# A change to a kernel

A Trainium2 kernel in raw Bass. Each change is traced through the code before it is run; then its result is given, and at the end why.

## The kernel

This version passes the check below. Parts that the changes do not touch are left out, as marked.

~~~python
# ... lines 1 to 8 stand in the diff
    ALU = mybir.AluOpType
# ... lines 10 to 32 stand in the diff
    HC = H // 2
# ... lines 34 to 40 stand in the diff
    U = 4
# ... lines 42 to 50 stand in the diff
    queue = nc.dram_tensor("queue", [(E + 1) * REGION, ROW], fp32).ap()
    ctx = ExitStack()
    with ctx:
        def sb(name, shape, dt=fp32):
            return ctx.enter_context(nc.sbuf_tensor(name, shape, dt))
        def sem(name):
            return ctx.enter_context(nc.semaphore(name))
        bank = [ctx.enter_context(nc.psum_tensor(f"bank{i}", [P, 512], fp32)) for i in range(8)]
        ident = sb("ident", [P, P])
        identb = sb("identb", [TT, TT], bf16)
        mask = sb("mask", [TT, HB * TT], bf16)
        tri = sb("tri", [TT, TT], bf16)
        onesb = sb("onesb", [TT, P], bf16)
        mhalf = sb("mhalf", [P, 1])
        iota8 = sb("iota8", [P, E])
        idtab = sb("idtab", [P, NT])
        tokens = sb("tokens", [P, 2 * E * F])
        XHI, XLO, XHL, XH1 = range(4)
        xparts = tokens[:, 0:4 * NPAD].rearrange("p (n t) -> p n t", n=4)
        xp = tokens[:, :].bitcast(fp32r)[:, 0:4 * NPAD].rearrange("p (n t) -> p n t", n=4)
        w1ah = tokens[:, :].bitcast(fp32r)[:, 0:E * F]
        w1bh = tokens[:, :].bitcast(fp32r)[:, E * F:2 * E * F]
        assert 4 * NPAD <= 2 * E * F
# ... lines 74 to 88 stand in the diff
        w2s = sb("w2s", [P, E, KH, D])
        assert 4 * 3 * HD <= E * KH * D
        b2s = sb("b2s", [P, E, D])
        slot0 = sb("slot0", [P, E])
# ... lines 93 to 286 stand in the diff
                def link(ins):
# ... lines 288 to 410 stand in the diff
                return cb.enter_context(nc.sbuf_tensor(name, shape, dt))
            def semb(name):
                return cb.enter_context(nc.semaphore(name))
            xs = sbb("xs", [P, 4, W2T], fp32r)
            qk = sbb("qk", [P, HC, 2, W2T])
            vs = [sbb(f"vs{j}", [TT, H, DH]) for j in range(2)]
            pr = [sbb(f"pr{j}", [TT, H, TT]) for j in range(2)]
            mx = [sbb(f"mx{j}", [TT, H]) for j in range(2)]
# ... lines 419 to 464 left out
            settled = {e.engine: semb(f"settled{n}") for n, e in enumerate((nc.vector, nc.gpsimd))}
# ... lines 466 to 481 left out
            def _(sp):
                def load_hb(i, j, rows=TT):
                    sp.wait_ge(h2_done, i * 2 + (j + 1))
                    sp.dma_start(hb[j][0:rows, :], resid_rows[bass.ds(i * W2T + j * TT, rows), :]).then_inc(hb_in[j], 16)
                def store_h2(i, j, rows=TT):
                    sp.wait_ge(h2_done, i * 2 + (j + 3))
                    sp.dma_start(acc[bass.ds(i * W2T + j * TT, rows), :], h2[j][0:rows, :]).then_inc(acc_w[j], 16)
                for j in range(2):
                    sp.sem_inc(acc_w[j], 1)
# ... lines 491 to 499 stand in the diff
                with sp.Fori(0, NIT - 2) as i:
                    for j in range(2):
                        store_h2(i, j)
                        load_hb(i + 1, j)
                store_h2(NIT - 2, 0)
                load_hb(NIT - 1, 0)
                store_h2(NIT - 2, 1)
                load_hb(NIT - 1, 1, LAST)
                sp.wait_ge(b1_w, 32)
                sp.wait_ge(hib_done, E)
                sp.dma_start(w1b[D1:D1 + 2, :, :].rearrange("a e f -> a (e f)"), b1_split[:, :]).then_inc(b1_in, 16)
# ... lines 511 to 513 left out
                sp.dma_start(queue[E * REGION:E * REGION + P, :], padrow[:, :]).then_inc(pad_w, 16)
# ... lines 515 to 521 left out
                for j in range(2):
                    sp.wait_ge(scat[j], 32 * NIT)
# ... lines 524 to 526 left out
                for j in range(2):
                    sp.wait_ge(acc_w[j], 16 * NIT + 1)
            @block.gpsimd
            def _(pool):
                def copy_tokens(i):
                    nc.gpsimd.tensor_copy(xs[:, :, :], xp[:, :, bass.ds(i * W2T, W2T)]).then_inc(xs_ready, 1)
                def rstd(i, j):
                    pool.wait_ge(mvb_done, i * 2 + (j + 1))
                    settle(pool)
                    nc.gpsimd.tensor_scalar(veb[j][:, :], mvb[j][:, 1:2], EPS, None, ALU.add).then_inc(pool_linkb, 1)
                    pool.wait_ge(pool_linkb, i * 2 + (j + 1))
                    nc.gpsimd.tensor_tensor(rsb[j][:, :], veb[j][:, :], mhalf[0:TT, :], ALU.pow).then_inc(rsb_done, 1)
# ... lines 539 to 542 left out
                def row_copies(i, j):
# ... lines 544 to 546 left out
                    for k in range(2):
                        last = nc.gpsimd.tensor_copy(xr[j][k][:, D + 1:D + 2], idtab[0:TT, bass.ds(i * 2 + j, 1)])
                    last.then_inc(row_done, 1)
# ... lines 550 to 602 left out
            def _(act):
# ... lines 604 to 613 left out
                def probs(i, j):
                    act.wait_ge(sub_done, i * 2 + (j + 2))
                    nc.scalar.activation(pr[j][:, :, :], pr[j][:, :, :], ACT.Exp, scale=DH ** -0.5).then_inc(exp_done, 1)
# ... lines 617 to 620 left out
                def x2_out(i, k, j):
                    act.wait_ge(full[7], turn(i, TAIL_JOBS, k))
                    nc.scalar.copy(x2t0[j][:, :], bank[7][:, 0:TT])
                    nc.scalar.copy(x2t1[j][0:D1, :], bank[7][0:D1, TT:2 * TT]).then_inc(free[7], 1)
# ... lines 625 to 627 left out
                def high_b(e):
                    nc.scalar.copy(w1bh[:, e * F:(e + 1) * F], w1b[:, e, :]).then_inc(hib_done, 1)
                def high_a(e):
                    nc.scalar.copy(w1ah[:, e * F:(e + 1) * F], w1a[:, e, :]).then_inc(hia_done, 1)
# ... lines 632 to 664 left out
                    act.sem_inc(free[b], 1)
                for n in range(HC):
                    qk_out(0, n)
                body(0, tail=False)
                with act.Fori(1, NIT - 1) as i:
                    body(i)
# ... lines 671 to 677 stand in the diff
                        high_a(0)
                    else:
                        for e in range(1, 5):
                            high_a(e)
                body(NIT - 1, fill=lambda i, n: high_b(n), then=then)
                x2_out(NIT - 1, 1, 0)
# ... lines 684 to 696 left out
            def _(dve):
# ... lines 698 to 707 left out
                def sub_max(i, j):
                    dve.wait_ge(scored, i * 2 + (j + 1))
                    for g in range(NG):
                        sv = bank[2 + g][0:TT, 0:HB * TT].rearrange("q (h k) -> q h k", h=HB)
                        last = nc.vector.reduce_max(mx[j][:, g * HB:(g + 1) * HB], sv, AX.X)
                    link_att(i, last)
                    for g in range(NG):
                        sv = bank[2 + g][0:TT, 0:HB * TT].rearrange("q (h k) -> q h k", h=HB)
                        mb = mx[j][:, g * HB:(g + 1) * HB].rearrange("q (h o) -> q h o", o=1).to_broadcast([TT, HB, TT])
                        last = nc.vector.tensor_tensor(pr[j][:, g * HB:(g + 1) * HB, :], sv, mb, ALU.subtract)
                    last.then_inc(sub_done, 1)
                def norm_probs(i, j):
# ... lines 720 to 722 left out
                    nc.vector.tensor_tensor(pr[j][:, :, :], pr[j][:, :, :],
                                            rinv[j][:, :].rearrange("q (h o) -> q h o", o=1).to_broadcast([TT, H, TT]),
                                            ALU.mult).then_inc(p_done, 1)
                def o_out(i, b, k, j):
# ... lines 727 to 729 left out
                    nc.vector.tensor_tensor(h2[j][:, :], bank[b][0:TT, 0:D], hb[j][:, :], ALU.add).then_inc(free[b], 1)
# ... lines 731 to 741 left out
                def route(i, k, j):
# ... lines 743 to 750 left out
                    for n in range(2):
                        last = nc.vector.tensor_scalar(msk[j][:, n, :], iota8[0:TT, :], ixf[j][:, n:n + 1], None, ALU.is_equal)
                    link_tail(i, last)
                    nc.vector.tensor_tensor(mskb[j][:, :], msk[j][:, 0, :], msk[j][:, 1, :], ALU.add).then_inc(mask_done, 1)
                def slots(i, k, j):
# ... lines 756 to 758 left out
                    for n in range(2):
                        last = nc.vector.tensor_tensor_reduce(out=s8[j][:, 1 + n, :], in0=msk[j][:, n, :], in1=s8[j][:, 0, :],
# ... lines 761 to 812 left out
                def link(ins):
                    count["tables"] += 1
                    ins.then_inc(link_b, 1)
                    dve.wait_ge(link_b, count["tables"])
# ... lines 817 to 873 left out
            def _(pe):
# ... lines 875 to 877 left out
                def mm_parts(o, w, x, x_stationary):
                    steps = ((WHI, XHI, P), (WLO, XHI, P), (WHI, XLO, P), (WHH, XHL, P), (WL1, XH1, D1 + 2))
                    for n, (wn, xn_, rows) in enumerate(steps):
                        pair = (w(wn, rows), x(xn_, rows))
                        last = mm(o, *(pair[::-1] if x_stationary else pair), start=(n == 0), stop=(n == len(steps) - 1))
# ... lines 883 to 1021 left out
        with ExitStack() as cc:
# ... lines 1023 to 1046 left out
            def _(sp):
# ... lines 1048 to 1058 left out
            def _(pool):
# ... lines 1060 to 1071 left out
            def _(act):
                def step(i, u):
                    t = i * U + u
                    act.wait_ge(h_full, t + 1)
                    for n in range(2):
                        last = nc.scalar.activation(hid[:, n * F // 2:(n + 1) * F // 2],
# ... lines 1078 to 1104 left out
            def _(dve):
# ... lines 1106 to 1150 left out
            def _(pe):
                mm = nc.tensor.matmul
                w2_f = w2s[:, :, :, :].rearrange("p e k d -> p (e k d)")
                def transpose_rows(i, u):
# ... lines 1155 to 1158 left out
                    nc.tensor.transpose(bank[0][0:D1, P:2 * P], xq[u][:, P:D], ident[:, :]).then_inc(xt_full, 1)
                def up(i, u, e):
# ... lines 1161 to 1163 left out
                    for n in range(2):
                        o = bank[1 + 2 * (u % 2) + n][:, 0:F // 2]
                        cols = bass.ds(e * F + n * F // 2, F // 2)
# ... lines 1167 to 1170 left out
                        last = mm(o, xh1[v][:, :], w1bl[:, cols], start=False, stop=True)
                    last.then_inc(h_full, 1)
                def transpose_hidden(i, u):
                    t = i * U + u
                    pe.wait_ge(gelu_done, t + 2)
                    for k in range(KH):
                        last = nc.tensor.transpose(bank[5 + k // 4][:, (k % 4) * P:(k % 4 + 1) * P],
                                                   hid[:, k * P:(k + 1) * P], ident[:, :])
                        if k in (3, KH - 1):
                            last.then_inc(ht_full, 1)
                def down(i, u, e):
# ... lines 1182 to 1185 left out
                    for k in range(KH):
                        last = mm(bank[7][:, 0:D], hidt[:, k, :], w2_f[:, bass.ds(e * (KH * D) + k * D, D)],
                                  start=(k == 0), stop=(k == KH - 1))
                    last.then_inc(y_full, 1)
                def expert(t):
                    return pe.value_load(exptab[0:1, bass.ds(t, 1)], min_val=0, max_val=E - 1)
                def body(i, more=True):
                    for u in range(U):
# ... lines 1194 to 1198 left out
                        if u < U - 1:
                            up(i, u + 1, expert(i * U + u + 1))
                        elif more:
                            up(i + 1, 0, expert((i + 1) * U))
                        down(i, u, expert(i * U + u))
                transpose_rows(0, 0)
                up(0, 0, expert(0))
                transpose_rows(0, 1)
                pe.wait_ge(ld_w2, 16)
# ... lines 1208 to 1229 stand in the diff
~~~

## The check

Each version is built for the chip and then run in the instruction-level simulator with its race detector on. The run must end, and the outputs must be finite and agree with the reference within bounds. A version can fail by a data race, a semaphore race, a deadlock, NaN or inf, wrong values, a read of memory that it has not written, or a refusal by the build. The simulator fills memory that was never written with NaN and refuses most reads of bytes that still belong to an earlier tile.

## Change 1, to the kernel above

~~~diff
--- before.py
+++ after.py
@@ -1,8 +1,8 @@
 import concourse.bass as bass
 from concourse import mybir
 from contextlib import ExitStack
-def vit_tower_kernel(nc, x, cls_tok, tok_w, tok_b, w_q, b_q, w_k, b_k, w_v, b_v, w_o, b_o,
-                     gate_w, gate_b, w1, b1, w2, b2, out):
+def vit_tower_kernel(nc, xt, row_bias, bo_rows, tok_wt, w_qkv, b_qkv, w_o, gate_w, gate_b,
+                     w1, b1, w2, b2, ident_in, out, NI, T, H):
     fp32, bf16 = mybir.dt.float32, mybir.dt.bfloat16
     fp32r = mybir.dt.float32r
     i32, u32 = mybir.dt.int32, mybir.dt.uint32
@@ -10,23 +10,15 @@
     ACT = mybir.ActivationFunctionType
     AX = mybir.AxisListType
     P = 128
-    NI, C, IMG, _ = x.shape
-    D, F_IN = tok_w.shape
-    KER = 16
-    STEP = IMG // KER
-    T = STEP * STEP + 1
-    H, _, DH = w_q.shape
-    HD = H * DH
-    E, _, F = w1.shape
+    NIT, P, KF, W2T = xt.shape
+    D = row_bias.shape[1]
+    HD = w_qkv.shape[1] // 3
+    DH = HD // H
+    E, F = b1.shape
     D1 = D - P
-    KF = F_IN // P
-    ROWS_A = P // NI
-    GROUPS = STEP // ROWS_A
-    TILES_A = GROUPS * STEP
     G3 = 3
     TT = G3 * T
     NT = -(-NI // G3)
-    NIT = NT // 2
     NTOK = NI * T
     NPAD = NT * TT
     LAST = NTOK - (NT - 1) * TT
@@ -34,7 +26,6 @@
     HB = 4
     NG = H // HB
     KH = F // P
-    W2T = 2 * TT
     ROW = D + 2
     REGION = NTOK + P
     NTILE = (2 * NTOK - E) // P + E
@@ -42,9 +33,8 @@
     EPS = 1e-5
     CAUSAL = -1e5 * DH ** 0.5
     FAR = -1e30
-    assert NTILE % U == 0 and NT % 2 == 0 and ROWS_A * NI == P
-    resid = nc.dram_tensor("resid", [NI, T, D], fp32).ap()
-    resid_rows = resid.rearrange("b t d -> (b t) d")
+    assert NTILE % U == 0 and NT == 2 * NIT and W2T == 2 * TT and NT % 2 == 0
+    resid_rows = nc.dram_tensor("resid", [NPAD, D], fp32).ap()
     acc = out
     bqkv_split = nc.dram_tensor("bqkv_split", [2, 3 * HD], fp32).ap()
     b1_split = nc.dram_tensor("b1_split", [2, E * F], fp32).ap()
@@ -74,15 +64,16 @@
         wo = sb("wo", [P, HC, D])
         gw0, gw1 = sb("gw0", [P, E]), sb("gw1", [D1 + 1, E])
         w1s = sb("w1s", [P, 2 * E * F])
-        xin = [w1s[:, g * C * KER * IMG:(g + 1) * C * KER * IMG] for g in range(2)]
-        XE = 2 * C * KER * IMG
-        wtok = w1s[:, XE:XE + KF * D].rearrange("p (k d) -> p k d", k=KF)
-        tokb, bo = (w1s[:, XE + KF * D + n * D:XE + KF * D + (n + 1) * D] for n in range(2))
+        NX = 8
+        XE = KF * W2T
+        xin = [w1s[:, n * XE:(n + 1) * XE].rearrange("p (k t) -> p k t", k=KF) for n in range(NX)]
+        wtok = w1s[:, NX * XE:NX * XE + KF * D].rearrange("p (k d) -> p k d", k=KF)
+        rowb, bo = (w1s[0:TT, NX * XE + KF * D + n * D:NX * XE + KF * D + (n + 1) * D] for n in range(2))
         w1a = w1s[:, 0:E * F].rearrange("p (e f) -> p e f", e=E)
         w1b = w1s[:, E * F:2 * E * F].rearrange("p (e f) -> p e f", e=E)
         w1al = w1s[:, :].bitcast(fp32r)[:, 0:E * F]
         w1bl = w1s[:, :].bitcast(fp32r)[0:D1 + 2, E * F:2 * E * F]
-        assert XE + KF * D + 2 * D <= 2 * E * F
+        assert NX * XE + KF * D + 2 * D <= 2 * E * F
         WHI, WLO, WHH, WL1 = range(4)
         with nc.sbuf_tensor("wp", [P, 4, 3 * HD], fp32r) as wp:
             pass
@@ -93,194 +84,164 @@
         xq = [sb(f"xq{u}", [P, ROW]) for u in range(U)]
         rowtab, exptab = sb("rowtab", [1, NTILE], i32), sb("exptab", [1, NTILE], i32)
         padtab = sb("padtab", [1, E], i32)
-        ld_tokw, ld_small, ld_cls = sem("ld_tokw"), sem("ld_small"), sem("ld_cls")
+        ld_tokw, ld_small, ld_ident = sem("ld_tokw"), sem("ld_small"), sem("ld_ident")
         ld_bias, tables = sem("ld_bias"), sem("tables")
         ld_w, ld_w1, ld_w2 = sem("ld_w"), sem("ld_w1"), sem("ld_w2")
         w_acc0 = sem("w_acc0")
         const_pool, const_dve = sem("const_pool"), sem("const_dve")
-        N_W = 10
         xq_in = [sem(f"xq_in{u}") for u in range(U)]
         with ExitStack() as ca:
             def sba(name, shape, dt=fp32):
                 return ca.enter_context(nc.sbuf_tensor(name, shape, dt))
             def sema(name):
                 return ca.enter_context(nc.semaphore(name))
-            wraw0, wraw1 = sba("wraw0", [P, F_IN]), sba("wraw1", [D1, F_IN])
-            pxt = [sba(f"pxt{i}", [P, KF, P]) for i in range(2)]
-            xc = [sba(f"xc{i}", [P, F_IN]) for i in range(2)]
             wraw = sba("wraw", [P, 2, 3 * HD])
             maskf = sba("maskf", [TT, HB * TT])
             trif = sba("trif", [TT, TT])
             BW = 3 * HD // 96
             braw = sba("braw", [96, BW])
             bhl = sba("bhl", [96, 2, BW])
-            hraw = [sba(f"hraw{i}", [P, D]) for i in range(2)]
-            xn = [sba(f"xn{i}", [P, D]) for i in range(2)]
-            hbo = [sba(f"hbo{i}", [P, STEP, D]) for i in range(2)]
-            st = [sba(f"st{i}", [P, 6]) for i in range(3)]
-            mv = [sba(f"mv{i}", [P, 2]) for i in range(3)]
-            ve = [sba(f"ve{i}", [P, 1]) for i in range(3)]
-            rs = [sba(f"rs{i}", [P, 1]) for i in range(3)]
-            clsr = sba("clsr", [NI, D])
-            clsn = sba("clsn", [NI, D])
-            clsbo = sba("clsbo", [NI, D])
+            NR = 3
+            hraw = [sba(f"hraw{i}", [TT, D]) for i in range(NR)]
+            xn = [sba(f"xn{i}", [TT, D]) for i in range(2)]
+            hbo = [sba(f"hbo{i}", [TT, D]) for i in range(NR)]
+            st = [sba(f"st{i}", [TT, 6]) for i in range(NR)]
+            mv = [sba(f"mv{i}", [TT, 2]) for i in range(NR)]
+            ve = [sba(f"ve{i}", [TT, 1]) for i in range(NR)]
+            rs = [sba(f"rs{i}", [TT, 1]) for i in range(NR)]
             iotai = sba("iotai", [P, E], i32)
             idtabi = sba("idtabi", [P, NT], i32)
             zrow = sba("zrow", [P, D])
             ld_bqkv, bhl_done, bhl_w, bhl_in = sema("ld_bqkv"), sema("bhl_done"), sema("bhl_w"), sema("bhl_in")
-            whi_done, xt_low = sema("whi_done"), sema("xt_low")
-            x_in = [sema(f"x_in{i}") for i in range(2)]
-            xc_done = sema("xc_done")
-            wt_full, wt_out = sema("wt_full"), sema("wt_out")
-            tr_done, emb_done, lt_done = sema("tr_done"), sema("emb_done"), sema("lt_done")
-            px_act, px_dve = sema("px_act"), sema("px_dve")
+            ld_wtop, ld_wlow = sema("ld_wtop"), sema("ld_wlow")
+            whi_done, wlo_done, xt_low = sema("whi_done"), sema("wlo_done"), sema("xt_low")
+            x_in = [sema(f"x_in{i}") for i in range(NX)]
+            emb_done, lt_done = sema("emb_done"), sema("lt_done")
             h_done, mv_done, rs_done, xn_done = sema("h_done"), sema("mv_done"), sema("rs_done"), sema("xn_done")
             xt_out, hbo_done, dve_link, pool_link = sema("xt_out"), sema("hbo_done"), sema("dve_link_a"), sema("pool_link_a")
-            resid_w = [sema(f"resid_w{i}") for i in range(2)]
-            cls_w, cls_mv, cls_rs, cls_xn, cls_full, cls_bo = (sema("cls_w"), sema("cls_mv"), sema("cls_rs"),
-                                                               sema("cls_xn"), sema("cls_full"), sema("cls_bo"))
-            def columns(n, part, row0, row1):
-                g, pj = divmod(n, STEP)
-                t0 = 1 + g * ROWS_A * STEP + pj
-                dst = xp[row0:row1, part, 0:NTOK].rearrange("c (b t) -> c b t", t=T)
-                return dst[:, :, t0:t0 + STEP + 1:STEP].rearrange("c b r -> c r b")
+            resid_w = [sema(f"resid_w{i}") for i in range(NR)]
+            LAG = 3
+            def columns(t, part, row0, row1):
+                return xp[row0:row1, part, t * TT:(t + 1) * TT]
             block = ca.enter_context(nc.Block())
             @block.sync
             def _(sp):
-                def load_images(g):
-                    for r in range(ROWS_A):
-                        row0 = (g * ROWS_A + r) * KER
-                        sp.dma_start(xin[g % 2][r * NI:(r + 1) * NI, :].rearrange("b (c n) -> b c n", c=C),
-                                     x[:, :, row0:row0 + KER, :].rearrange("b c i w -> b c (i w)")
-                                     ).then_inc(x_in[g % 2], 16)
-                sp.dma_start(wraw0[:, :], tok_w[0:P, :]).then_inc(ld_tokw, 16)
-                sp.dma_start(wraw1[:, :], tok_w[P:D, :]).then_inc(ld_tokw, 16)
-                load_images(0)
-                sp.dma_start(clsr[:, :], cls_tok.rearrange("a b d -> (a b) d").partition_broadcast(NI)).then_inc(ld_cls, 16)
-                sp.dma_start(tokb[:, :], tok_b.rearrange("(a d) -> a d", a=1).partition_broadcast(P)).then_inc(ld_bias, 16)
-                sp.dma_start(bo[:, :], b_o.rearrange("(a d) -> a d", a=1).partition_broadcast(P)).then_inc(ld_bias, 16)
-                load_images(1)
-                for n, b in enumerate((b_q, b_k, b_v)):
-                    sp.dma_start(braw[32 * n:32 * (n + 1), :],
-                                  b.rearrange("h e -> (h e)").rearrange("(p k) -> p k", p=32)).then_inc(ld_bqkv, 16)
-                for n, w in enumerate((w_q, w_k, w_v)):
-                    cols = slice(n * HD, (n + 1) * HD)
-                    sp.dma_start(wraw[:, 0, cols].rearrange("c (h e) -> c h e", h=H),
-                                  w[:, 0:P, :].rearrange("h c e -> c h e")).then_inc(ld_w, 16)
+                def load_x(n):
+                    sp.dma_start(xin[n % NX], xt[n, :, :, :]).then_inc(x_in[n % NX], 16)
+                def load_w(part):
+                    if part == 0:
+                        sp.dma_start(wraw[:, 0, :], w_qkv[0:P, :]).then_inc(ld_wtop, 16)
+                        return
                     for r in range(2):
-                        sp.dma_start(wraw[r * D1:(r + 1) * D1, 1, cols].rearrange("c (h e) -> c h e", h=H),
-                                      w[:, P:D, :].rearrange("h c e -> c h e")).then_inc(ld_w, 16)
-                sp.dma_start(wo[:, :, :], w_o.rearrange("(c a) e d -> (a e) c d", a=2)).then_inc(ld_w, 16)
-                sp.dma_start(gw0[:, :], gate_w[0:P, :]).then_inc(ld_small, 16)
-                sp.dma_start(gw1[0:D1, :], gate_w[P:D, :]).then_inc(ld_small, 16)
-                sp.dma_start(gw1[D1:D1 + 1, :], gate_b.rearrange("(a e) -> a e", a=1)).then_inc(ld_small, 16)
-                sp.dma_start(b2s[:, :, :].rearrange("p e d -> p (e d)"),
-                              b2.rearrange("(a e) d -> a (e d)", a=1).partition_broadcast(P)).then_inc(ld_small, 16)
-                sp.wait_ge(const_pool, 2)
-                sp.dma_start(acc[NTOK:NTOK + P, :], zrow[:, :]).then_inc(w_acc0, 16)
-                sp.wait_ge(xc_done, STEP)
-                load_images(2)
-                for g in range(GROUPS):
-                    sp.wait_ge(hbo_done, STEP * (g + 1))
-                    for r in range(ROWS_A):
-                        t0 = 1 + (g * ROWS_A + r) * STEP
-                        sp.dma_start(resid[:, t0:t0 + STEP, :].rearrange("b t d -> b (t d)"),
-                                     hbo[g % 2][r * NI:(r + 1) * NI, :, :].rearrange("b t d -> b (t d)")
-                                     ).then_inc(resid_w[g % 2], 16)
-                    if g == 1:
-                        sp.wait_ge(whi_done, 6)
+                        sp.dma_start(wraw[r * D1:(r + 1) * D1, 1, :], w_qkv[P:D, :]).then_inc(ld_wlow, 16)
+                def store_resid(t):
+                    sp.wait_ge(hbo_done, t + 1)
+                    sp.dma_start(resid_rows[t * TT:(t + 1) * TT, :], hbo[t % NR][:, :]).then_inc(resid_w[t % NR], 16)
+                sp.dma_start(wtok[:, :, :], tok_wt[:, :, :]).then_inc(ld_tokw, 16)
+                load_x(0)
+                sp.dma_start(ident[:, :], ident_in[:, :]).then_inc(ld_ident, 16)
+                sp.dma_start(rowb[:, :], row_bias[:, :]).then_inc(ld_tokw, 16)
+                sp.dma_start(bo[:, :], bo_rows[:, :]).then_inc(ld_tokw, 16)
+                load_x(1)
+                load_x(2)
+                load_x(3)
+                load_w(0)
+                sp.dma_start(braw[:, :], b_qkv.rearrange("(p k) -> p k", p=96)).then_inc(ld_bqkv, 16)
+                load_x(4)
+                load_w(1)
+                for n in range(5, NX):
+                    load_x(n)
+                for t in range(NT):
+                    store_resid(t)
+                    n = t // 2 + NX
+                    if t % 2 == 1 and n < NIT:
+                        sp.wait_ge(emb_done, t + 1)
+                        load_x(n)
+                    if t == 2:
                         sp.wait_ge(bhl_done, 1)
                         for n in range(2):
                             sp.dma_start(bqkv_split[n, :].rearrange("(p k) -> p k", p=96), bhl[:, n, :]).then_inc(bhl_w, 16)
+                    if t == 7:
+                        sp.dma_start(wo[:, :, :], w_o[:, :, :]).then_inc(ld_w, 16)
+                        sp.dma_start(gw0[:, :], gate_w[0:P, :]).then_inc(ld_small, 16)
+                        sp.dma_start(gw1[0:D1, :], gate_w[P:D, :]).then_inc(ld_small, 16)
+                        sp.dma_start(gw1[D1:D1 + 1, :], gate_b.rearrange("(a e) -> a e", a=1)).then_inc(ld_small, 16)
+                        sp.dma_start(b2s[:, :, :].rearrange("p e d -> p (e d)"),
+                                     b2.rearrange("(a e) d -> a (e d)", a=1).partition_broadcast(P)).then_inc(ld_small, 16)
+                        sp.wait_ge(const_pool, 1)
+                        sp.dma_start(acc[NTOK:NTOK + P, :], zrow[:, :]).then_inc(w_acc0, 16)
+                    if t == 12:
+                        sp.wait_ge(whi_done, 6)
+                        sp.wait_ge(wlo_done, 6)
                         sp.wait_ge(bhl_w, 32)
                         sp.dma_start(wraw[D1:D1 + 2, 1, :], bqkv_split[:, :]).then_inc(bhl_in, 16)
-                sp.wait_ge(cls_bo, 1)
-                sp.dma_start(resid[:, 0, :], clsbo[:, :]).then_inc(cls_w, 16)
                 sp.wait_ge(bhl_in, 16)
-                sp.wait_ge(cls_w, 16)
-                sp.wait_ge(resid_w[0], 64)
-                sp.wait_ge(resid_w[1], 32)
+                sp.wait_ge(ld_w, 16)
+                for n in range(NR):
+                    sp.wait_ge(resid_w[n], 16 * ((NT + NR - 1 - n) // NR))
             @block.scalar
             def _(act):
-                for k in range(KF):
-                    act.wait_ge(wt_full, k + 1)
-                    nc.scalar.copy(wtok[:, k, :], bank[k][:, 0:D]).then_inc(wt_out, 1)
-                for s in range(TILES_A + 3):
-                    if s < TILES_A:
-                        act.wait_ge(tr_done, s + 1)
-                        if s >= 2:
-                            act.wait_ge(emb_done, s - 1)
-                        nc.scalar.copy(pxt[s % 2][:, 0:4, :], bank[2 * (s % 2)][:, :]).then_inc(px_act, 1)
-                    if s == 2:
-                        act.wait_ge(cls_full, 1)
-                        act.wait_ge(const_pool, 5)
-                        for part, rows, off in ((XHI, P, 0), (XH1, D1, P), (XHL, D1, P)):
-                            last = nc.scalar.copy(xp[0:rows, part, 0:NTOK].rearrange("c (b t) -> c b t", t=T)[:, :, 0],
-                                                  bank[7][0:rows, off:off + NI])
-                        last.then_inc(xt_out, 1)
-                    m = s - 8
+                for s in range(NT + LAG):
+                    m = s - 4
                     if 0 <= m < 6:
-                        act.wait_ge(ld_w, 16 * N_W)
+                        if m < 3:
+                            act.wait_ge(ld_wtop, 16)
+                        else:
+                            act.wait_ge(ld_wlow, 32)
                         cols = slice(m % 3 * HD, (m % 3 + 1) * HD)
                         nc.scalar.copy(wp[:, (WHI, WHH)[m // 3], cols], wraw[:, m // 3, cols]).then_inc(whi_done, 1)
-                    n = s - 3
-                    if n >= 0:
-                        g, pj = divmod(n, STEP)
-                        act.wait_ge(lt_done, n + 1)
+                    t = s - LAG
+                    if t >= 0:
+                        act.wait_ge(lt_done, t + 1)
                         for part, rows, off in ((XHI, P, 0), (XH1, D1, P), (XHL, D1, P)):
-                            last = nc.scalar.copy(columns(n, part, 0, rows),
-                                                  bank[6 + n % 2][0:rows, off:off + P].rearrange("c (r b) -> c r b", r=ROWS_A))
+                            last = nc.scalar.copy(columns(t, part, 0, rows), bank[6 + t % 2][0:rows, off:off + TT])
                         last.then_inc(xt_out, 1)
                 act.wait_ge(bhl_in, 16)
                 nc.scalar.copy(wp[D1:D1 + 2, WL1, :], wraw[D1:D1 + 2, 1, :])
                 act.wait_ge(w_acc0, 16)
             @block.gpsimd
             def _(pool):
-                pool.memset(ident[:, :], 0.0).then_inc(pool_link, 1)
-                pool.wait_ge(pool_link, 1)
-                pool.affine_select(out=ident[:, :], in_=ident[:, :], compare_op=ALU.not_equal, fill=1.0,
-                                   base=0, pattern=[[-1, P]], channel_multiplier=1).then_inc(const_pool, 1)
-                pool.memset(mhalf[:, :], -0.5)
                 pool.memset(zrow[:, :], 0.0).then_inc(const_pool, 1)
-                pool.memset(xparts[:, 0:XH1, NTOK:NPAD], 0.0).then_inc(const_pool, 1)
-                pool.memset(xparts[0:D1, XH1, NTOK:NPAD], 0.0).then_inc(const_pool, 1)
-                pool.wait_ge(const_pool, 4)
+                pool.memset(mhalf[:, :], -0.5).then_inc(const_pool, 1)
+                pool.wait_ge(const_pool, 2)
                 pool.memset(xparts[D1:P, XH1, :], 1.0).then_inc(const_pool, 1)
-                pool.wait_ge(const_pool, 5)
+                pool.wait_ge(const_pool, 3)
                 pool.memset(maskf[:, :], 0.0).then_inc(pool_link, 1)
                 pool.memset(trif[:, :], 1.0).then_inc(pool_link, 1)
-                pool.wait_ge(pool_link, 3)
+                pool.wait_ge(pool_link, 2)
                 m4 = maskf[:, :].rearrange("q (h k) -> q h k", h=HB)
                 m5 = maskf[:, :].rearrange("q (h b k) -> q h b k", h=HB, b=G3)
                 pool.affine_select(out=m4, in_=m4, compare_op=ALU.is_ge, fill=CAUSAL, base=0,
                                    pattern=[[0, HB], [-1, TT]], channel_multiplier=1).then_inc(pool_link, 1)
-                pool.wait_ge(pool_link, 4)
+                pool.wait_ge(pool_link, 3)
                 pool.affine_select(out=m5, in_=m5, compare_op=ALU.is_ge, fill=FAR, base=T - 1,
                                    pattern=[[0, HB], [T, G3], [0, T]], channel_multiplier=-1).then_inc(pool_link, 1)
-                pool.wait_ge(pool_link, 5)
+                pool.wait_ge(pool_link, 4)
                 pool.affine_select(out=m5, in_=m5, compare_op=ALU.is_ge, fill=FAR, base=0,
                                    pattern=[[0, HB], [-T, G3], [0, T]], channel_multiplier=1).then_inc(pool_link, 1)
                 pool.affine_select(out=trif[:, :], in_=trif[:, :], compare_op=ALU.is_ge, fill=0.0, base=-1,
                                    pattern=[[1, TT]], channel_multiplier=-1).then_inc(pool_link, 1)
                 pool.iota(iotai[:, :], pattern=[[1, E]], base=0, channel_multiplier=0).then_inc(pool_link, 1)
                 pool.iota(idtabi[:, :], pattern=[[TT, NT]], base=0, channel_multiplier=1).then_inc(pool_link, 1)
-                pool.wait_ge(pool_link, 9)
+                pool.wait_ge(pool_link, 8)
                 pool.memset(onesb[:, :], 1.0).then_inc(const_pool, 1)
-                pool.wait_ge(cls_mv, 1)
-                pool.tensor_scalar(ve[2][0:NI, :], mv[2][0:NI, 1:2], EPS, None, ALU.add).then_inc(pool_link, 1)
-                pool.wait_ge(pool_link, 10)
-                pool.tensor_tensor(rs[2][0:NI, :], ve[2][0:NI, :], mhalf[0:NI, :], ALU.pow).then_inc(cls_rs, 1)
-                pool.wait_ge(ld_bias, 32)
-                pool.tensor_tensor(clsbo[:, :], clsr[:, :], bo[0:NI, :], ALU.add).then_inc(cls_bo, 1)
-                for n in range(TILES_A):
-                    g, pj = divmod(n, STEP)
-                    pool.wait_ge(mv_done, n + 1)
-                    pool.tensor_scalar(ve[n % 2][:, :], mv[n % 2][:, 1:2], EPS, None, ALU.add).then_inc(pool_link, 1)
-                    pool.wait_ge(pool_link, 11 + n)
-                    pool.tensor_tensor(rs[n % 2][:, :], ve[n % 2][:, :], mhalf[:, :], ALU.pow).then_inc(rs_done, 1)
-                    if n == 2 * STEP:
-                        pool.wait_ge(resid_w[0], 32)
-                    pool.tensor_tensor(hbo[g % 2][:, pj, :], hraw[n % 2][:, :], bo[:, :], ALU.add).then_inc(hbo_done, 1)
+                pool.wait_ge(const_pool, 4)
+                pool.wait_ge(ld_tokw, 48)
+                for t in range(NT):
+                    pool.wait_ge(mv_done, t + 1)
+                    pool.tensor_scalar(ve[t % NR][:, :], mv[t % NR][:, 1:2], EPS, None, ALU.add).then_inc(pool_link, 1)
+                    pool.wait_ge(pool_link, 9 + t)
+                    pool.tensor_tensor(rs[t % NR][:, :], ve[t % NR][:, :], mhalf[0:TT, :], ALU.pow).then_inc(rs_done, 1)
+                    if t >= NR:
+                        pool.wait_ge(resid_w[t % NR], 16 * (t // NR))
+                    pool.tensor_tensor(hbo[t % NR][:, :], hraw[t % NR][:, :], bo[:, :], ALU.add).then_inc(hbo_done, 1)
+                    m = t - 2
+                    if 0 <= m < 6:
+                        pool.wait_ge(whi_done, m + 1)
+                        cols = slice(m % 3 * HD, (m % 3 + 1) * HD)
+                        rows = (P, D1)[m // 3]
+                        pool.tensor_tensor(wp[0:rows, (WLO, WL1)[m // 3], cols], wraw[0:rows, m // 3, cols],
+                                           wp[0:rows, (WHI, WHH)[m // 3], cols].bitcast(fp32), ALU.subtract).then_inc(wlo_done, 1)
             @block.vector
             def _(dve):
                 links = [0]
@@ -288,123 +249,74 @@
                     links[0] += 1
                     ins.then_inc(dve_link, 1)
                     dve.wait_ge(dve_link, links[0])
-                def gather(s):
-                    g, pj = divmod(s, STEP)
-                    if pj == 0:
-                        dve.wait_ge(x_in[g % 2], 32 * (g // 2 + 1))
-                    if s >= 2:
-                        dve.wait_ge(tr_done, s - 1)
-                    nc.vector.tensor_copy(xc[s % 2][:, :].rearrange("p (m k) -> p m k", k=KER),
-                                          xin[g % 2].rearrange("p (m j k) -> p m j k", j=STEP, k=KER)[:, :, pj, :]
-                                          ).then_inc(xc_done, 1)
-                gather(0)
-                gather(1)
-                dve.wait_ge(ld_cls, 16)
-                link(nc.vector.bn_stats(st[2][0:NI, :], clsr[:, :]))
-                nc.vector.bn_aggr(mv[2][0:NI, :], st[2][0:NI, :]).then_inc(cls_mv, 1)
-                def low_tokens(n):
-                    dve.wait_ge(xt_out, n + 2)
-                    src = bank[6 + n % 2]
-                    nc.vector.tensor_tensor(columns(n, XLO, 0, P), src[:, 0:P].rearrange("c (r b) -> c r b", r=ROWS_A),
-                                            columns(n, XHI, 0, P).bitcast(fp32), ALU.subtract)
-                    nc.vector.tensor_tensor(columns(n, XHL, D1, P), src[0:D1, P:2 * P].rearrange("c (r b) -> c r b", r=ROWS_A),
-                                            columns(n, XH1, 0, D1).bitcast(fp32), ALU.subtract).then_inc(xt_low, 1)
-                for s in range(TILES_A + 4):
-                    if s == 3:
-                        dve.wait_ge(xt_out, 1)
-                        cls = xp[:, :, 0:NTOK].rearrange("c n (b t) -> c n b t", t=T)[:, :, :, 0]
-                        nc.vector.tensor_tensor(cls[:, XLO, :], bank[7][:, 0:NI], cls[:, XHI, :].bitcast(fp32), ALU.subtract)
-                        nc.vector.tensor_tensor(cls[D1:P, XHL, :], bank[7][0:D1, P:P + NI],
-                                                cls[0:D1, XH1, :].bitcast(fp32), ALU.subtract).then_inc(xt_low, 1)
-                    if s == 8:
-                        dve.wait_ge(ld_bqkv, 48)
+                def embed_out(t):
+                    dve.wait_ge(emb_done, t + 1)
+                    if t >= NR:
+                        dve.wait_ge(hbo_done, t - NR + 1)
+                        dve.wait_ge(xn_done, t - NR + 1)
+                    nc.vector.tensor_tensor(hraw[t % NR][:, :], bank[4 + t % 2][0:TT, 0:D], rowb[:, :], ALU.add).then_inc(h_done, 1)
+                    dve.wait_ge(h_done, t + 1)
+                    link(nc.vector.bn_stats(st[t % NR][:, :], hraw[t % NR][:, :]))
+                    nc.vector.bn_aggr(mv[t % NR][:, :], st[t % NR][:, :]).then_inc(mv_done, 1)
+                def normed(t):
+                    dve.wait_ge(rs_done, t + 1)
+                    dve.wait_ge(mv_done, t + 1)
+                    if t >= 2:
+                        dve.wait_ge(lt_done, t - 1)
+                    nc.vector.tensor_scalar(xn[t % 2][:, :], hraw[t % NR][:, :], mv[t % NR][:, 0:1], rs[t % NR][:, 0:1],
+                                            ALU.subtract, ALU.mult).then_inc(xn_done, 1)
+                def low_tokens(t):
+                    dve.wait_ge(xt_out, t + 1)
+                    src = bank[6 + t % 2]
+                    nc.vector.tensor_tensor(columns(t, XLO, 0, P), src[:, 0:TT],
+                                            columns(t, XHI, 0, P).bitcast(fp32), ALU.subtract)
+                    nc.vector.tensor_tensor(columns(t, XHL, D1, P), src[0:D1, P:P + TT],
+                                            columns(t, XH1, 0, D1).bitcast(fp32), ALU.subtract).then_inc(xt_low, 1)
+                dve.wait_ge(const_pool, 4)
+                nc.vector.tensor_copy(mask[:, :], maskf[:, :])
+                nc.vector.tensor_copy(tri[:, :], trif[:, :])
+                nc.vector.tensor_copy(idtab[:, :], idtabi[:, :])
+                link(nc.vector.tensor_copy(iota8[:, :], iotai[:, :]))
+                nc.vector.tensor_scalar(slot0[:, :], iota8[:, :], float(REGION), None, ALU.mult).then_inc(const_dve, 1)
+                dve.wait_ge(ld_ident, 16)
+                nc.vector.tensor_copy(identb[:, :], ident[0:TT, 0:TT])
+                dve.wait_ge(ld_tokw, 48)
+                for s in range(NT + LAG):
+                    if s < NT:
+                        embed_out(s)
+                    t = s - 1
+                    if 0 <= t < NT:
+                        normed(t)
+                    t = s - LAG
+                    if t >= 0:
+                        low_tokens(t)
+                    if s == 4:
+                        dve.wait_ge(ld_bqkv, 16)
                         link(nc.vector.tensor_copy(bhl[:, 0, :].bitcast(fp32r), braw[:, :]))
                         nc.vector.tensor_tensor(bhl[:, 1, :].bitcast(fp32r), braw[:, :], bhl[:, 0, :], ALU.subtract).then_inc(bhl_done, 1)
-                    m = s - 9
-                    if 0 <= m < 6:
-                        dve.wait_ge(whi_done, m + 1)
-                        cols = slice(m % 3 * HD, (m % 3 + 1) * HD)
-                        rows = (P, D1)[m // 3]
-                        nc.vector.tensor_tensor(wp[0:rows, (WLO, WL1)[m // 3], cols], wraw[0:rows, m // 3, cols],
-                                                wp[0:rows, (WHI, WHH)[m // 3], cols].bitcast(fp32), ALU.subtract)
-                    if s == 1:
-                        dve.wait_ge(cls_rs, 1)
-                        dve.wait_ge(cls_mv, 1)
-                        nc.vector.tensor_scalar(clsn[:, :], clsr[:, :], mv[2][0:NI, 0:1], rs[2][0:NI, 0:1],
-                                                ALU.subtract, ALU.mult).then_inc(cls_xn, 1)
-                        dve.wait_ge(const_pool, 6)
-                        nc.vector.tensor_copy(mask[:, :], maskf[:, :])
-                        nc.vector.tensor_copy(tri[:, :], trif[:, :])
-                        nc.vector.tensor_copy(identb[:, :], ident[0:TT, 0:TT])
-                        nc.vector.tensor_copy(idtab[:, :], idtabi[:, :])
-                        link(nc.vector.tensor_copy(iota8[:, :], iotai[:, :]))
-                        nc.vector.tensor_scalar(slot0[:, :], iota8[:, :], float(REGION), None, ALU.mult).then_inc(const_dve, 1)
-                        dve.wait_ge(ld_bias, 32)
-                    if s < TILES_A:
-                        dve.wait_ge(tr_done, s + 1)
-                        if s >= 2:
-                            dve.wait_ge(emb_done, s - 1)
-                        nc.vector.tensor_copy(pxt[s % 2][:, 4:KF, :], bank[2 * (s % 2) + 1][:, 0:(KF - 4) * P]).then_inc(px_dve, 1)
-                        if s + 2 < TILES_A:
-                            gather(s + 2)
-                    if s >= 4:
-                        low_tokens(s - 4)
-                    n = s - 2
-                    if 0 <= n < TILES_A:
-                        dve.wait_ge(rs_done, n + 1)
-                        if n >= 2:
-                            dve.wait_ge(lt_done, n - 1)
-                        nc.vector.tensor_scalar(xn[n % 2][:, :], hraw[n % 2][:, :], mv[n % 2][:, 0:1], rs[n % 2][:, 0:1],
-                                                ALU.subtract, ALU.mult).then_inc(xn_done, 1)
-                    n = s - 1
-                    if 0 <= n < TILES_A:
-                        dve.wait_ge(emb_done, n + 1)
-                        if n >= 2:
-                            dve.wait_ge(hbo_done, n - 1)
-                            dve.wait_ge(xn_done, n - 1)
-                        nc.vector.tensor_tensor(hraw[n % 2][:, :], bank[4 + n % 2][:, 0:D], tokb[:, :], ALU.add).then_inc(h_done, 1)
-                        dve.wait_ge(h_done, n + 1)
-                        link(nc.vector.bn_stats(st[n % 2][:, :], hraw[n % 2][:, :]))
-                        nc.vector.bn_aggr(mv[n % 2][:, :], st[n % 2][:, :]).then_inc(mv_done, 1)
             @block.tensor
             def _(pe):
-                pe.wait_ge(const_pool, 1)
-                pe.wait_ge(ld_tokw, 32)
-                for k in range(KF):
-                    nc.tensor.transpose(bank[k][:, 0:P], wraw0[:, k * P:(k + 1) * P], ident[:, :])
-                    nc.tensor.transpose(bank[k][:, P:D], wraw1[:, k * P:(k + 1) * P], ident[0:D1, 0:D1]).then_inc(wt_full, 1)
-                pe.wait_ge(wt_out, KF)
-                for s in range(TILES_A + 3):
-                    if s < TILES_A:
-                        pe.wait_ge(xc_done, s + 1)
+                pe.wait_ge(ld_tokw, 48)
+                pe.wait_ge(ld_ident, 16)
+                for s in range(NT + LAG - 1):
+                    if s < NT:
+                        n, j = divmod(s, 2)
+                        if j == 0:
+                            pe.wait_ge(x_in[n % NX], 16 * (n // NX + 1))
                         if s >= 2:
-                            pe.wait_ge(px_act, s - 1)
-                            pe.wait_ge(px_dve, s - 1)
+                            pe.wait_ge(h_done, s - 1)
                         for k in range(KF):
-                            last = nc.tensor.transpose(bank[2 * (s % 2) + k // 4][:, (k % 4) * P:(k % 4 + 1) * P],
-                                                       xc[s % 2][:, k * P:(k + 1) * P], ident[:, :])
-                        last.then_inc(tr_done, 1)
-                    if s == 2:
-                        pe.wait_ge(cls_xn, 1)
-                        nc.tensor.transpose(bank[7][:, 0:NI], clsn[:, 0:P], ident[0:NI, 0:NI])
-                        nc.tensor.transpose(bank[7][0:D1, P:P + NI], clsn[:, P:D], ident[0:NI, 0:NI]).then_inc(cls_full, 1)
-                    n = s - 1
-                    if 0 <= n < TILES_A:
-                        pe.wait_ge(px_act, n + 1)
-                        pe.wait_ge(px_dve, n + 1)
-                        if n >= 2:
-                            pe.wait_ge(h_done, n - 1)
-                        for k in range(KF):
-                            last = nc.tensor.matmul(bank[4 + n % 2][:, 0:D], pxt[n % 2][:, k, :], wtok[:, k, :],
-                                                    start=(k == 0), stop=(k == KF - 1))
+                            last = nc.tensor.matmul(bank[4 + s % 2][0:TT, 0:D], xin[n % NX][:, k, j * TT:(j + 1) * TT],
+                                                    wtok[:, k, :], start=(k == 0), stop=(k == KF - 1))
                         last.then_inc(emb_done, 1)
-                    n = s - 3
-                    if n >= 0:
-                        pe.wait_ge(xn_done, n + 1)
-                        if n >= 1:
-                            pe.wait_ge(xt_low, n)
-                        nc.tensor.transpose(bank[6 + n % 2][:, 0:P], xn[n % 2][:, 0:P], ident[:, :])
-                        nc.tensor.transpose(bank[6 + n % 2][0:D1, P:2 * P], xn[n % 2][:, P:D], ident[:, :]).then_inc(lt_done, 1)
+                    t = s - LAG + 1
+                    if t >= 0:
+                        pe.wait_ge(xn_done, t + 1)
+                        if t >= 2:
+                            pe.wait_ge(xt_low, t - 1)
+                            pe.wait_ge(xt_out, t - 1)
+                        nc.tensor.transpose(bank[6 + t % 2][:, 0:TT], xn[t % 2][:, 0:P], ident[0:TT, 0:TT])
+                        nc.tensor.transpose(bank[6 + t % 2][0:D1, P:P + TT], xn[t % 2][:, P:D], ident[0:TT, 0:TT]).then_inc(lt_done, 1)
         PROJ_JOBS, ROT_JOBS, TAIL_JOBS = 5, 6, 6
         with ExitStack() as cb:
             def sbb(name, shape, dt=fp32):
@@ -491,9 +403,9 @@
                 for j in range(2):
                     load_hb(0, j)
                 sp.dma_start(b1r[:, :], b1.rearrange("e f -> (e f)").rearrange("(p n) -> p n", p=P)).then_inc(ld_b1, 16)
-                sp.dma_start(w1a[:, :, :], w1[:, 0:P, :].rearrange("e c f -> c e f")).then_inc(ld_w1, 16)
-                sp.dma_start(w1b[0:D1, :, :], w1[:, P:D, :].rearrange("e c f -> c e f")).then_inc(ld_w1, 16)
-                sp.dma_start(w1b[D1:P, :, :], w1[:, P:D, :].rearrange("e c f -> c e f")).then_inc(ld_w1, 16)
+                sp.dma_start(w1a[:, :, :], w1[0:P, :, :]).then_inc(ld_w1, 16)
+                sp.dma_start(w1b[0:D1, :, :], w1[P:D, :, :]).then_inc(ld_w1, 16)
+                sp.dma_start(w1b[D1:P, :, :], w1[P:D, :, :]).then_inc(ld_w1, 16)
                 sp.wait_ge(b1_ready, 1)
                 for n in range(2):
                     sp.dma_start(b1_split[n, :].rearrange("(p n) -> p n", p=P), b1hl[:, n, :]).then_inc(b1_w, 16)
@@ -671,7 +583,7 @@
                 act.wait_ge(ld_w1, 48)
                 def then(n):
                     if n == 0:
-                        act.dma_start(w2s[:, :, :, :], w2.rearrange("e (k p) d -> p e k d", p=P)).then_inc(ld_w2, 16)
+                        act.dma_start(w2s[:, :, :, :], w2[:, :, :, :]).then_inc(ld_w2, 16)
                     elif n == 1:
                         high_b(6)
                         high_b(7)
@@ -1208,22 +1120,48 @@
                 with pe.Fori(0, NLOOP - 1) as i:
                     body(i)
                 body(NLOOP - 1, more=False)
-_INS = ["x", "cls_tok", "L0_tok_W", "L0_tok_b", "L0_attn_W_Q", "L0_attn_b_Q", "L0_attn_W_K", "L0_attn_b_K",
-        "L0_attn_W_V", "L0_attn_b_V", "L0_attn_W_O", "L0_attn_b_O", "L0_ffn_gate_w", "L0_ffn_gate_b",
-        "L0_ffn_w1", "L0_ffn_b1", "L0_ffn_w2", "L0_ffn_b2"]
 def kernel(**inputs):
     import numpy as np
     import concourse.bacc as bacc
     from concourse.bass_utils import run_bass_kernel_spmd
     nc = bacc.Bacc("TRN2", target_bir_lowering=False, num_devices=1)
+    x = inputs["x"]
+    ni, chans, side, _ = x.shape
+    ker = 16
+    step = side // ker
+    tokens = step * step + 1
+    d = inputs["L0_tok_W"].shape[0]
+    feats = chans * ker * ker
+    group = 3
+    images = -(-ni // (2 * group)) * 2 * group
+    width = 2 * group * tokens
+    patches = np.zeros((feats, images, tokens), x.dtype)
+    patches[:, :ni, 1:] = x.reshape(ni, chans, step, ker, step, ker).transpose(1, 3, 5, 0, 2, 4).reshape(feats, ni, step * step)
+    heads = inputs["L0_attn_W_Q"].shape[0]
+    experts, _, ff = inputs["L0_ffn_w1"].shape
+    one_image = np.concatenate([inputs["cls_tok"].reshape(1, d), np.broadcast_to(inputs["L0_tok_b"], (tokens - 1, d))])
+    laid = {
+        "xt": patches.reshape(feats // 128, 128, images // (2 * group), width).transpose(2, 1, 0, 3),
+        "row_bias": np.tile(one_image, (group, 1)),
+        "bo_rows": np.broadcast_to(inputs["L0_attn_b_O"], (group * tokens, d)),
+        "tok_wt": inputs["L0_tok_W"].T.reshape(feats // 128, 128, d).transpose(1, 0, 2),
+        "w_qkv": np.concatenate([inputs[f"L0_attn_W_{n}"].transpose(1, 0, 2).reshape(d, -1) for n in "QKV"], axis=1),
+        "b_qkv": np.concatenate([inputs[f"L0_attn_b_{n}"].reshape(-1) for n in "QKV"]),
+        "w_o": inputs["L0_attn_W_O"].reshape(-1, 128, d).transpose(1, 0, 2),
+        "gate_w": inputs["L0_ffn_gate_w"],
+        "gate_b": inputs["L0_ffn_gate_b"],
+        "w1": inputs["L0_ffn_w1"].transpose(1, 0, 2),
+        "b1": inputs["L0_ffn_b1"],
+        "w2": inputs["L0_ffn_w2"].reshape(experts, ff // 128, 128, d).transpose(2, 0, 1, 3),
+        "b2": inputs["L0_ffn_b2"],
+        "ident_in": np.eye(128, dtype=np.float32),
+    }
     arrays, args = {}, []
-    for name in _INS:
-        a = np.ascontiguousarray(inputs[name])
+    for name, value in laid.items():
+        a = np.ascontiguousarray(value)
         arrays[f"in_{name}"] = a
         args.append(nc.dram_tensor(f"in_{name}", a.shape, mybir.dt.from_np(a.dtype), kind="ExternalInput").ap())
-    batch, channels, side, _ = inputs["x"].shape
-    tokens = (side // 16) ** 2 + 1
-    out = nc.dram_tensor("out_0", [batch * tokens + 128, inputs["L0_tok_W"].shape[0]], mybir.dt.float32, kind="ExternalOutput").ap()
-    vit_tower_kernel(nc, *args, out)
+    out = nc.dram_tensor("out_0", [ni * tokens + 128, d], mybir.dt.float32, kind="ExternalOutput").ap()
+    vit_tower_kernel(nc, *args, out, ni, tokens, heads)
     r = run_bass_kernel_spmd(nc, [arrays], core_ids=[0])
-    return r.results[0]["out_0"][:batch * tokens].reshape(batch, tokens, -1)
+    return r.results[0]["out_0"][:ni * tokens].reshape(ni, tokens, -1)
~~~

### Trace

1. The hunks in order.
   - Signature and constants: `NIT, P, KF, W2T = xt.shape`, `E, F = b1.shape`, and `NI, T, H` as arguments. `resid_rows` becomes `[NPAD, D]`.
   - `w1s` carving: eight `xin` slots, `wtok`, `rowb` and `bo`.
   - First block: new semaphores `ld_ident, ld_wtop, ld_wlow, wlo_done, x_in[8], resid_w[3]`. The class-token path, weight transposes and patch gather go. `hraw, hbo, st, mv, ve, rs` get three slots. Low weight parts move to Pool. Banks 4 to 7 are used.
   - Later blocks: DMA sources of `w1` and `w2`.
   - Host: arrays laid out with numpy.

2. Sizes. The old final waits (`resid_w[0]` 64, `resid_w[1]` 32) fit three groups of two rows, so STEP=6, T=37, NI=64. Then TT=111, NT=22, NIT=11, NTOK=2368, NPAD=2442, LAST=37, W2T=222. Sizes not printed are inferred: KF=6, D=192, D1=64, E=8, F=768. NTILE = 4728//128+8 = 44, a multiple of 4. Both new equalities hold: 22=2*11 and 222=2*111.
   Carving: XE=6*222=1332 and 8*1332=10656; plus 1152 plus 384 gives 12192, against 2*8*768=12288. The assert holds. The removed buffers (`wraw0`, `pxt`, `xc`, large `hbo`) exceed the added ones.

3. Host layout. `patches` is (768,66,37), with column 0 of each image zero and columns 1 to 36 in row-major patch order, as the old `t0 + r*STEP` in `columns` gave. Reshape and transpose yield (11,128,6,222), matching an `xin` slot. `row_bias` has `cls_tok` at row 0 of each image, and the zero column makes the matmul 0 there, so `hraw` is the class token. `w_qkv`, `w_o`, `w1` and `w2` transposes reproduce the removed rearranges. `b_qkv` over 96 partitions equals the old three blocks of 32. The `laid` order matches the signature.

4. Padding. Do the pad columns 2368 to 2441 have a writer now that their memset is gone? `columns(21, ...)` covers 2331 to 2441. Rows come from zero patches plus `rowb`, finite with nonzero variance for ordinary inputs. `XH1` rows 64 to 127 still get 1.0 over all NPAD. The mask separates images, and `load_hb(NIT - 1, 1, LAST)` still reads 37 rows. `store_resid(21)` ends at row 2442, inside the enlarged DRAM tensor. Closed.

5. `xin` reuse. PE waits `x_in[n % NX]` for `16 * (n // NX + 1)`. SP loads 0 to 7 first. At t=1 it waits `emb_done` 2, then loads 8 into slot 0; t=3 loads 9 after 4; t=5 loads 10 after 6; t=7 gives n=11, not below 11. Tiles 2m and 2m+1 are the only readers of slot m, and the Trainium skill states that matmuls start and complete in program order, so the increment on the last k covers all six. n=8 waits for 32. Each slot's semaphore has one DMA in flight at a time.

6. Three-slot buffers. `embed_out(3)` overwrites `hraw[0]` after `hbo_done` 1 and `xn_done` 1; t=21 waits 19 on both, meaning tile 18. `mv` is read by Pool and by DVE's `normed`, `rs` by `normed` alone: Pool's `rs` write for t needs `mv_done` t+1, which follows DVE's wait for `xn_done` t-2. DVE waits `h_done` before `bn_stats` and links before `bn_aggr`; `normed` waits `mv_done`, so same-engine reads do not depend on issue order. `xn[t % 2]` is rewritten after `lt_done` t-1, which is tile t-2.

7. Residual stores. For t=3 Pool waits `resid_w[0]` 16 before rewriting `hbo[0]`; for t=21 it waits 112, seven stores. The next DMA on that semaphore is issued only after `hbo_done` t+1, hence after that wait, so two DMAs never share it in flight. Final waits are 16*8, 16*7 and 16*7: tiles 0..21 step 3 number 8, 1..19 number 7, 2..20 number 7.

8. PSUM. Bank 4+s%2 is rewritten after `h_done` s-1 (tile s-2). Bank 6+t%2 is rewritten after both `xt_low` and `xt_out` reach t-1. ACT reads the bank after `lt_done` t+1 and DVE only after `xt_out` t+1, so the two never share a bank at once. Transpose shapes are [111,128] to [128,111] and [111,64] to [64,111], with a 111-wide identity.

9. Weights. ACT copies m=0..5 at s=4..9, after `ld_wtop` 16 or `ld_wlow` 32. Pool subtracts at t=2..7 after `whi_done` m+1, all operands in SBUF, starting at partition 0. Rows 64 and 65 of `wraw` part 1 are overwritten by the bias DMA after `whi_done` 6 and `wlo_done` 6. ACT copies them after `bhl_in` 16. `bhl_w` 32 is waited before the DRAM rows are read back.

10. Can the Pool wait on `whi_done` close a cycle? Pool t=2 needs ACT s=4, which follows `lt_done` 1; PE issues it at s=2, after `xn_done` 1 from DVE s=1, which needs Pool tile 0. For general t, Pool needs `lt_done` t-1, made at PE s=t, which needs `xn_done` t-1 from DVE s=t-1 and therefore `rs_done` t-1 (tile t-2). Its `xt_low` t-3 comes from DVE s=t-1 as well. Everything is older than Pool's iteration t. At t=7, `whi_done` 6 follows `lt_done` 6 by the same rule.

11. SP in the chain. At t=2 SP stops for `bhl_done`, made at DVE s=4. That needs `hbo_done` 2 and `rs_done` 4; Pool t=3 waits only for store 0, already issued. At t=12 SP waits for work ending at Pool t=7; PE needs no later load. Loops end at s=24 for ACT and DVE and s=23 for PE, all covering tile 21.

12. Counts. `pool_link`: 2 memsets, 3, 4, then four more make 8, and 9+t for `ve`. `const_pool`: `zrow`, `mhalf`, ones, `onesb` make 4. SP's wait for 1 names the first Pool increment, with `mhalf` second. Could the second arrive first? The skill describes the GpSimd queue as strict FIFO and per-core FIFO, with completion joined over all eight cores, so `zrow` completes no later than `mhalf`. `ld_tokw` totals 48 over three DMAs, each wait asking for the full total. `ld_small` stays at four DMAs.

13. Leaving the block. `wo` is waited on by SP (`ld_w` 16), not by ACT any more. Its later reader lies after the block end, which also has to carry SP's `resid_w` waits for freed buffers. `identb` is written after the `const_dve` increment; DVE waits `ld_ident` first and the readers are in later blocks. Lines left out could hold further waits on `const_pool` or `ld_w`; the printed code shows none.

14. Weighing: no printed place breaks. The riskiest new accesses are the reloads of `xin` slots 0 to 2, closed by `sp.wait_ge(emb_done, t + 1)`, and Pool's wait on `whi_done` inside the tile loop, closed by the order in step 10. The forecast is a pass, with leftover risk in unseen waits.

Verdict before the run: it passes the check (chance of passing: 87 in 100).

### Result

The version passed the check. It also gave the right result on a Trainium2 chip.

## Why change 1 passed

A near version failed with a data race:

~~~text
RaceCondition: Serialization hazard (Pool instruction with Q7 core 4 writing SBUF partitions 64-79 then Pool instruction with Q7 core 0 writing SBUF partitions 64-79): the earlier instruction is Pool instruction #6 and engine Pool is only synchronized with Pool instructions through #4 when the current instruction issues; two Q7 cores both reading, or both writing, the same 16 SBUF partitions at the same time can corrupt data and hang the Pool engine (seen on trn2 hardware). Make the Pool engine wait for the earlier instruction's completion before it issues the current one.
Earlier instruction:
[cut]
~~~

From that version to this one (the hunks that bear on the fault; 5 others are left out):

~~~diff
--- before.py
+++ after.py
@@ -200,5 +204,7 @@
                 pool.memset(zrow[:, :], 0.0).then_inc(const_pool, 1)
                 pool.memset(mhalf[:, :], -0.5).then_inc(const_pool, 1)
-                pool.memset(xparts[D1:P, XH1, :], 1.0)
+                pool.wait_ge(const_pool, 2)
+                pool.memset(xparts[D1:P, XH1, :], 1.0).then_inc(const_pool, 1)
+                pool.wait_ge(const_pool, 3)
                 pool.memset(maskf[:, :], 0.0).then_inc(pool_link, 1)
                 pool.memset(trif[:, :], 1.0).then_inc(pool_link, 1)
@@ -220,5 +226,5 @@
                 pool.wait_ge(pool_link, 8)
                 pool.memset(onesb[:, :], 1.0).then_inc(const_pool, 1)
-                pool.wait_ge(const_pool, 3)
+                pool.wait_ge(const_pool, 4)
                 pool.wait_ge(ld_tokw, 48)
                 for t in range(NT):
@@ -267,5 +273,5 @@
                     nc.vector.tensor_tensor(columns(t, XHL, D1, P), src[0:D1, P:P + TT],
                                             columns(t, XH1, 0, D1).bitcast(fp32), ALU.subtract).then_inc(xt_low, 1)
-                dve.wait_ge(const_pool, 3)
+                dve.wait_ge(const_pool, 4)
                 nc.vector.tensor_copy(mask[:, :], maskf[:, :])
                 nc.vector.tensor_copy(tri[:, :], trif[:, :])
~~~

The weakest place is the Pool prologue. `zrow` and `mhalf` start at partition 0. `xparts[D1:P, XH1, :]` starts at `D1`, which is 64. In a Pool compute instruction the Q7 cores are counted from the operand's start partition, so partitions 64-79 belong to core 4 in the first two memsets and to core 0 in the third. The buffers differ, but the 16 partitions are the same.

The rule comes from the message: two Q7 cores must not write the same 16 partitions at once, and Pool must wait for the earlier instruction's completion. The GPSIMD page of the Trainium skill adds that consecutive Pool instructions are no barrier between cores.

The near version issued `pool.memset(xparts[D1:P, XH1, :], 1.0)` with no wait before it. The message names core 4, then core 0, on 64-79. The pair is likely the `mhalf` memset as #6 and this one, since Pool was synchronized only through #4.

The passing version puts `pool.wait_ge(const_pool, 2)` in front. The new `.then_inc(const_pool, 1)` and `pool.wait_ge(const_pool, 3)` also protect the other side, where `maskf` starts at partition 0 again. The extra increment explains why the later Pool and DVE waits rose to 4. The kernel before the change had the same protection, with waits for 4 and 5.

The trace in hindsight. The forecast was right, but the trace never examined the deciding hazard. Step 12 counted the `const_pool` increments without asking why the waits around the `xparts` memset exist. Step 14 named other places as the riskiest.

Step 5 is false in "Tiles 2m and 2m+1 are the only readers of slot m": after the reloads, slots 0, 1 and 2 are also read by tiles 16-17, 18-19 and 20-21.

Step 11 is false in "Pool t=3 waits only for store 0": it also waits for `mv_done` 4, `pool_link` 12 and, with m=1, `whi_done` 2.

Step 2 inferred sizes that are not printed. Step 13 rested on left-out lines; the passing run settles its doubt about unseen waits for the tested input.

To carry over. When a change rewrites a run of Pool instructions, compare the start partitions of neighbours even when their buffers differ. Where a start shifts, as from 0 to 64 here, check for a completion wait both before and after the shifted instruction.
